# A change to a kernel

A Trainium2 kernel in Tile for eight cores. Each change is traced through the code before it is run; then its result is given, and at the end why.

## The inputs

From the reference program:

~~~python
kernel_name = 'mk_recurrent_d1_jaxref_r2_92911a'
~~~

The reference program's inputs, by name, type and shape, before any split over the cores:

~~~text
L0_attn_x: bfloat16 [4, 1024, 1024]
L0_attn_Wq: bfloat16 [1024, 1024]
L0_attn_Wk: bfloat16 [256, 1024]
L0_attn_Wv: bfloat16 [256, 1024]
L0_attn_Wo: bfloat16 [1024, 1024]
L0_ffn_in_gamma: bfloat16 [1024]
L0_ffn_in_beta: bfloat16 [1024]
L0_ffn_agg_w: bfloat16 [1024, 1024]
L0_ffn_agg_b: bfloat16 [1024]
L0_ffn_pn_gamma: bfloat16 [1024]
L0_ffn_pn_beta: bfloat16 [1024]
L0_ffn_d1_w: bfloat16 [1024, 4096]
L0_ffn_d1_b: bfloat16 [4096]
L0_ffn_d2_w: bfloat16 [4096, 1024]
L0_ffn_d2_b: bfloat16 [1024]
L0_ffn_bc_w: bfloat16 [1024, 1024]
L0_ffn_bc_b: bfloat16 [1024]
L0_ffn_gate_w: bfloat16 [1024, 1024]
L0_ffn_gate_b: bfloat16 [1024]
L0_ffn_out_gamma: bfloat16 [1024]
L0_ffn_out_beta: bfloat16 [1024]
~~~

## The kernel

This version passes the check below.

~~~python
import numpy as np
import concourse.bass as bass
import concourse.tile as tile
from concourse import mybir
from concourse.masks import make_identity
from concourse.libnrt import (
    PhysicalAddress,
    get_dma_mask_from_physical,
    logical_to_physical_core_id,
)
F32 = mybir.dt.float32
BF16 = mybir.dt.bfloat16
AF = mybir.ActivationFunctionType
OP = mybir.AluOpType
AX = mybir.AxisListType
ENG = mybir.EngineType
ALL8 = ("core_a", "core_b", "hbm")
GROUPS = [list(range(8))]
def input_shard_spec():
    return {
        "L0_attn_x": (("core_a", "core_b"), None, None),
        "L0_attn_Wq": ("hbm", None),
        "L0_attn_Wk": ("hbm", None),
        "L0_attn_Wv": ("hbm", None),
        "L0_attn_Wo": ("hbm", None),
        "L0_ffn_agg_w": (None, "hbm"),
        "L0_ffn_agg_b": ("hbm",),
        "L0_ffn_d1_w": (None, ALL8),
        "L0_ffn_d1_b": (ALL8,),
        "L0_ffn_d2_w": (ALL8, None),
        "L0_ffn_bc_w": (None, "hbm"),
        "L0_ffn_bc_b": ("hbm",),
        "L0_ffn_gate_w": (None, "hbm"),
        "L0_ffn_gate_b": ("hbm",),
        "L0_ffn_out_gamma": ("hbm",),
        "L0_ffn_out_beta": ("hbm",),
    }
def route(arm, rank):
    lg = arm.logical
    dst = logical_to_physical_core_id(lg - lg % 8 + rank, arm.node_id_4, trn_type="TRN2")
    pa = PhysicalAddress.from_phys(dst)
    return pa, get_dma_mask_from_physical(arm.pa.phys, dst)
def bits(mask):
    return bin(mask).count("1")
def pick(mask, n):
    out, got = 0, 0
    for e in range(16):
        if mask >> e & 1 and got < n:
            out |= 1 << e
            got += 1
    return out
def kernel(tc, ins, outs):
    nc = tc.nc
    out = outs[0]
    i = {k.replace("L0_attn_", "").replace("L0_ffn_", ""): v for k, v in ins.items()}
    i = {k: v[:] for k, v in i.items()}
    x = i["x"]
    x = x.rearrange("b t c -> (b t) c")
    V, S, G, T, SP = nc.vector, nc.scalar, nc.gpsimd, nc.tensor, nc.sync
    eye = nc.inline_tensor(
        np.repeat(np.repeat(np.eye(4, dtype=np.float32), 2, axis=0)[:, None, :], 128, axis=1), name="eye4"
    )
    gat = nc.dram_tensor("gat", [4, 1024, 1024], BF16)
    from contextlib import ExitStack
    with ExitStack() as es:
        pool = lambda name, bufs=1: es.enter_context(tc.sbuf_pool(name=name, bufs=bufs))
        const, work = pool("const"), pool("work", 2)
        pp = es.enter_context(tc.psum_pool(name="ps", bufs=1))
        NC = 4
        r_agg = const.tile([4, 8, 128], F32, name="r_agg")
        r_d2 = [const.tile([32, 8, 128], BF16, name=f"r_d2_{k}") for k in range(4)]
        yo = [const.tile([128, 4, 256], BF16, name=f"yo{c}") for c in range(NC)]
        r_st = [const.tile([128, 2, 2], F32, name=f"r_st{c}") for c in range(NC)]
        cc = es.enter_context(
            tc.collective(
                replica_groups=GROUPS,
                shared_outs=[r_agg[:]] + [r[:] for r in r_d2] + [t[:] for t in yo] + [t[:] for t in r_st] + [gat[:]],
                sems=5 + 2 * NC + 8,
            )
        )
        s_agg, s_d2, s_st = cc.sems[0], cc.sems[1:5], cc.sems[5 : 5 + NC]
        s_y, s_out = cc.sems[5 + NC : 5 + 2 * NC], cc.sems[5 + 2 * NC : 13 + 2 * NC]
        pid = SP.partition_id()
        h = pid & 1
        xt = const.tile([128, 8, 1024], BF16, name="xt", tag="xt")
        xv = x.rearrange("(t p) c -> p t c", p=128)
        wq_n = const.tile([128, 4, 1024], BF16, name="wq_n", tag="natA")
        wk_n = const.tile([128, 1024], BF16, name="wk_n")
        wv_n = const.tile([128, 1024], BF16, name="wv_n")
        wo_n = const.tile([128, 4, 2, 512], BF16, name="wo_n")
        gw = const.tile([128, 8, 512], BF16, name="gw")
        aw = const.tile([128, 8, 512], BF16, name="aw", tag="natB")
        d1 = const.tile([128, 8, 512], BF16, name="d1")
        d2 = const.tile([128, 4, 1024], BF16, name="d2")
        bw = const.tile([128, 8, 512], BF16, name="bw")
        xh = const.tile([128, 8, 512], BF16, name="xh")
        kp = lambda w: w.rearrange("(k p) o -> p k o", p=128)
        gam = const.tile([128, 512], BF16, name="gam")
        bet = const.tile([128, 512], BF16, name="bet")
        rowv = lambda a: a.rearrange("(o f) -> o f", o=1)
        held = []
        def ld(o, in_):
            d = SP.dma_start(out=o, in_=in_)
            if held:
                tc.add_manual_dep(d.ins, held[0].ins.name, mybir.DependencyInfo(mybir.DependencyClass.Sync, mybir.DependencyReason.DATA), reason="keep the DMA queues short for the send")
            return d
        def load(o, in_, n):
            step = 8 // n
            for k in range(0, 8, step):
                ld(o[:, k : k + step], in_[:, k : k + step])
        def ld_x(t):
            ld(xt[:, t, :], xv[:, t, :])
        xr8 = const.tile([8, 128], BF16, name="xr8")
        ld(xr8[:], x[1023, :].rearrange("(k p) -> k p", p=128))
        load(aw[:], kp(i["agg_w"]), 4)
        ld_x(0)
        ld_x(1)
        ld(wk_n[:], i["Wk"])
        ld_x(2)
        ld_x(3)
        ld(wv_n[:], i["Wv"])
        wqv = i["Wq"].rearrange("(o p) c -> p o c", p=128)
        for o in range(4):
            ld(wq_n[:, o, :], wqv[:, o, :])
        def loads2():
            load(d1[:], kp(i["d1_w"]), 4)
            for o in range(4):
                ld(d2[:, o, :], kp(i["d2_w"])[:, o, :])
            for t in range(4, 8):
                ld_x(t)
        def loads3():
            load(gw[:], kp(i["gate_w"]), 4)
            load(bw[:], kp(i["bc_w"]), 4)
            for t in range(0, 8, 2):
                ld(xh[:, t : t + 2, :], xv[:, t : t + 2, bass.ds(h * 512, 512)])
            ld(gam[:], rowv(i["out_gamma"]).broadcast_to([128, 512]))
            ld(bet[:], rowv(i["out_beta"]).broadcast_to([128, 512]))
            wov = i["Wo"].rearrange("(o p) c -> p o c", p=128)
            for o in range(0, 4, 2):
                ld(wo_n[:, o : o + 2, 0, :], wov[:, o : o + 2, bass.ds(h * 512, 512)])
                ld(wo_n[:, o : o + 2, 1, :], wov[:, o : o + 2, bass.ds(512 - h * 512, 512)])
        sel = const.tile([128, 4], F32, name="sel")
        SP.dma_start(out=sel[:], in_=eye[bass.ds(pid, 1), :, :].rearrange("o p f -> (o p) f"))
        prm = const.tile([48, 128], BF16, name="prm")
        row = 0
        at = {}
        for nm in ["in_gamma", "in_beta", "agg_b", "pn_gamma", "pn_beta", "d1_b", "d2_b"]:
            n = i[nm].shape[0] // 128
            S.dma_start(out=prm[row : row + n, :], in_=i[nm].rearrange("(k p) -> k p", p=128))
            at[nm] = (row, n)
            row += n
        gb = const.tile([1, 512], BF16, name="gb")
        bcb = const.tile([1, 512], BF16, name="bcb")
        rowv = lambda a: a.rearrange("(o f) -> o f", o=1)
        S.dma_start(out=gb[:], in_=rowv(i["gate_b"]))
        S.dma_start(out=bcb[:], in_=rowv(i["bc_b"]))
        nh = const.tile([128, 8], F32, name="nh")
        V.memset(nh[:], -0.5)
        ident = const.tile([128, 128], BF16, name="ident")
        make_identity(nc, ident[:])
        ident4 = const.tile([4, 4], F32, name="ident4")
        V.tensor_copy(out=ident4[:], in_=ident[0:4, 0:4])
        inv_n = const.tile([128, 128], F32, name="inv_n")
        V.memset(inv_n[:], 1.0 / 1024)
        ones_b = const.tile([1, 128], BF16, name="ones_b")
        V.memset(ones_b[:], 1.0)
        m_band0 = const.tile([128, 128], BF16, name="m_band0")
        V.memset(m_band0[:], 1.0)
        G.affine_select(out=m_band0[:], in_=m_band0[:], pattern=[[-1, 128]], compare_op=OP.is_gt, fill=0.0, base=0, channel_multiplier=1)
        G.memset(m_band0[0:4, :], 1.0)
        def ps_s(shape, dt, name):
            return pp.tile(shape, dt, tag="S", bufs=2, name=name)
        def ps_acc(shape, dt, name):
            return pp.tile(shape, dt, tag="acc", bufs=2, name=name)
        def ps_mm(shape, dt, name):
            return pp.tile(shape, dt, tag="mm", bufs=1, name=name)
        def ps_ch(shape, dt, name):
            return pp.tile(shape, dt, tag="ch", bufs=1, name=name)
        ptp = ps_ch([128, 48], BF16, "ptp")
        T.transpose(ptp[:], prm[:, :], ident[0:48, 0:48])
        prmT = const.tile([128, 48], F32, name="prmT")
        V.tensor_copy(out=prmT[:], in_=ptp[:])
        P = lambda nm: prmT[:, at[nm][0] : at[nm][0] + at[nm][1]]
        perblk = lambda a, n: a.rearrange("p (k o) -> p k o", o=1).broadcast_to([128, a.shape[1], n])
        xnT = const.tile([128, 8, 1024], BF16, name="xnT")
        mr = const.tile([128, 8, 2], F32, name="mr")
        flip = [0]
        def evac(o, in_):
            flip[0] ^= 1
            if flip[0]:
                V.tensor_copy(out=o, in_=in_)
            else:
                S.copy(out=o, in_=in_)
        def ln_tile(t):
            st = work.tile([128, 2, 6], F32, name="st")
            for k in range(2):
                V.bn_stats(out=st[:, k, :], in_=xt[:, t, k * 512 : k * 512 + 512])
            V.bn_aggr(out=mr[:, t, :], in_=st[:])
            V.tensor_scalar(out=mr[:, t, 1:2], in0=mr[:, t, 1:2], scalar1=1e-5, scalar2=None, op0=OP.add)
            G.tensor_tensor(out=mr[:, t, 1:2], in0=mr[:, t, 1:2], in1=nh[:, 0:1], op=OP.pow)
            xn_t = work.tile([128, 1024], BF16, name="xn_t")
            V.tensor_scalar(out=xn_t[:], in0=xt[:, t, :], scalar1=mr[:, t, 0:1], scalar2=mr[:, t, 1:2], op0=OP.subtract, op1=OP.mult)
            ps = ps_s([128, 8, 128], BF16, "tps")
            for k in range(8):
                T.transpose(ps[:, k, :], xn_t[:, k * 128 : k * 128 + 128], ident[:])
            S.copy(out=xnT[:, :, t * 128 : t * 128 + 128], in_=ps[:])
        def w_tr(src, dst):
            ps = ps_s([128, 8, 128], BF16, "tps")
            for k in range(8):
                T.transpose(ps[:, k, :], src(k), ident[:])
            evac(dst, ps[:])
        wkT = const.tile([128, 8, 128], BF16, name="wkT")
        wvT = const.tile([128, 8, 128], BF16, name="wvT")
        wqT = const.tile([128, 8, 4, 2, 64], BF16, name="wqT")
        woT = const.tile([128, 2, 4, 512], BF16, name="woT")
        th2 = const.tile([128, 2, 8, 4], F32, name="th2")
        th = th2[:, 0]
        def chain_ln(t2, n, dst, eps, twice=False):
            V.tensor_tensor(out=t2[:, 1], in0=t2[:, 0], in1=t2[:, 0], op=OP.mult)
            ps = ps_ch([128, 16 * n], F32, "cps")
            T.matmul(ps[:], lhsT=inv_n[:], rhs=t2.rearrange("p a k b -> p (a k b)"), start=True, stop=True)
            sm = work.tile([128, 2, n], F32, name=f"sm_{n}")
            V.tensor_reduce(out=sm[:], in_=ps[:].rearrange("p (a k b) -> p a b k", a=2, k=8), axis=AX.X, op=OP.add)
            m2 = work.tile([128, n], F32, name=f"m2_{n}")
            V.tensor_tensor(out=m2[:], in0=sm[:, 0], in1=sm[:, 0], op=OP.mult)
            if twice:
                V.tensor_tensor(out=m2[:], in0=sm[:, 1], in1=m2[:], op=OP.subtract)
                V.tensor_scalar(out=m2[:], in0=m2[:], scalar1=1.0 + eps[1], scalar2=eps[0] * eps[1], op0=OP.mult, op1=OP.add)
            else:
                V.scalar_tensor_tensor(out=m2[:], in0=sm[:, 1], scalar=eps, in1=m2[:], op0=OP.add, op1=OP.subtract)
            G.tensor_tensor(out=m2[:], in0=m2[:], in1=nh[:, 0:n], op=OP.pow)
            V.tensor_tensor(out=dst, in0=t2[:, 0], in1=sm[:, 0].rearrange("p (o b) -> p o b", o=1).broadcast_to([128, 8, n]), op=OP.subtract)
            return m2
        chain = []
        def stage(gap, cost):
            return lambda f: chain.append((gap, cost, f))
        def stats_mm(t2, n):
            V.tensor_tensor(out=t2[:, 1], in0=t2[:, 0], in1=t2[:, 0], op=OP.mult)
            ps = ps_ch([128, 16 * n], F32, "cps")
            T.matmul(ps[:], lhsT=inv_n[:], rhs=t2.rearrange("p a k b -> p (a k b)"), start=True, stop=True)
            sm = work.tile([128, 2, n], F32, name=f"sm_{n}")
            V.tensor_reduce(out=sm[:], in_=ps[:].rearrange("p (a k b) -> p a b k", a=2, k=8), axis=AX.X, op=OP.add)
            m2 = work.tile([128, n], F32, name=f"m2_{n}")
            V.tensor_tensor(out=m2[:], in0=sm[:, 0], in1=sm[:, 0], op=OP.mult)
            return sm, m2
        bcol = lambda a, k: a.rearrange("p (o b) -> p o b", o=1).broadcast_to([128, k, a.shape[1]])
        xl2 = const.tile([128, 2, 8, 1], F32, name="xl2")
        xz = const.tile([128, 8, 1], F32, name="xz")
        xln = const.tile([128, 8, 1], BF16, name="xln")
        identf = const.tile([128, 128], F32, name="identf")
        G.tensor_copy(out=identf[:], in_=ident[:])
        @stage(0.0, 0.1)
        def _():
            xps = ps_ch([128, 8], BF16, "xps")
            T.transpose(xps[:], xr8[:], ident[0:8, 0:8])
            V.tensor_copy(out=xl2[:, 0, :, 0], in_=xps[:])
        @stage(0.6, 0.2)
        def _():
            sm, m2 = stats_mm(xl2[:], 1)
            V.tensor_tensor(out=m2[:], in0=sm[:, 1], in1=m2[:], op=OP.subtract)
            V.tensor_scalar(out=m2[:], in0=m2[:], scalar1=1.0 + 1e-6, scalar2=1e-11, op0=OP.mult, op1=OP.add)
            G.tensor_tensor(out=m2[:], in0=m2[:], in1=nh[:, 0:1], op=OP.pow)
            V.tensor_tensor(out=xz[:], in0=xl2[:, 0], in1=bcol(sm[:, 0], 8), op=OP.subtract)
            V.scalar_tensor_tensor(out=xz[:], in0=xz[:], scalar=m2[:, 0:1], in1=perblk(P("in_gamma"), 1), op0=OP.mult, op1=OP.mult)
            V.tensor_tensor(out=xln[:], in0=xz[:], in1=perblk(P("in_beta"), 1), op=OP.add)
        asb = const.tile([128, 4], F32, name="asb")
        @stage(1.8, 0.8)
        def _():
            aps = ps_ch([128, 4], F32, "aps")
            for m in range(4):
                for k in range(8):
                    T.matmul(aps[:, m : m + 1], lhsT=aw[:, k, m * 128 : m * 128 + 128], rhs=xln[:, k, :], start=k == 0, stop=k == 7)
            V.tensor_tensor(out=asb[:], in0=aps[:], in1=P("agg_b"), op=OP.add)
        atb = const.tile([4, 128], F32, name="atb")
        @stage(0.4, 0.3)
        def _():
            ats = ps_ch([4, 128], F32, "ats")
            T.transpose(ats[:], asb[:], identf[:])
            V.tensor_copy(out=atb[:], in_=ats[:])
            inc = cc.remote_dma_broadcast_einops(r_agg[:], atb[:], remote_sem=s_agg, repeat="R p f -> S p R f")
            held[:] = [cc.last_trigger]
            loads2()
            held[:] = []
            cc.wait_inc(s_agg, inc, acquire=[r_agg[:]])
        pnb = const.tile([128, 8], BF16, name="pnb")
        d1b = const.tile([128, 4], F32, name="d1b")
        @stage(5.0, 0.3)
        def _():
            tps = ps_ch([128, 8, 4], F32, "thp")
            for r in range(8):
                T.matmul(tps[:, r, :], lhsT=r_agg[:, r, :], rhs=ident4[:], start=True, stop=True)
            V.tensor_copy(
                out=th.rearrange("p (h m) b -> p h m b", h=2),
                in_=tps[:].rearrange("p (b h) m -> p h m b", h=2),
            )
        def chain_step(step):
            tz = work.tile([128, 8, 4], F32, name="tzc")
            tT = work.tile([128, 8, 4], BF16, name="tT")
            rstd = []
            @stage(0.6, 0.25)
            def _():
                sm, m2 = stats_mm(th2[:], 4)
                V.tensor_tensor(out=tz[:], in0=th, in1=bcol(sm[:, 0], 8), op=OP.subtract)
                V.tensor_tensor(out=tT[:], in0=tz[:], in1=perblk(P("pn_gamma"), 4), op=OP.mult)
                V.scalar_tensor_tensor(out=m2[:], in0=sm[:, 1], scalar=1e-6, in1=m2[:], op0=OP.add, op1=OP.subtract)
                G.tensor_tensor(out=m2[:], in0=m2[:], in1=nh[:, 0:4], op=OP.pow)
                V.tensor_tensor(out=th, in0=th, in1=perblk(P("d2_b"), 4), op=OP.add)
                rstd.append(m2)
            if step == 0:
                @stage(0.3, 0.8)
                def _():
                    V.tensor_copy(out=pnb[:], in_=P("pn_beta"))
                    fps = ps_mm([128, 4], F32, "fps")
                    for m in range(4):
                        for k in range(8):
                            T.matmul(fps[:, m : m + 1], lhsT=d1[:, k, m * 128 : m * 128 + 128], rhs=pnb[:, k : k + 1], start=k == 0, stop=k == 7)
                    V.tensor_tensor(out=d1b[:], in0=fps[:], in1=P("d1_b"), op=OP.add)
            hg = work.tile([128, 4, 4], BF16, name="hg")
            @stage(0.9, 0.8)
            def _():
                hps = ps_ch([128, 4, 4], F32, "hps")
                for m in range(4):
                    for k in range(8):
                        T.matmul(hps[:, m, :], lhsT=d1[:, k, m * 128 : m * 128 + 128], rhs=tT[:, k, :], start=k == 0, stop=k == 7)
                hs = work.tile([128, 4, 4], F32, name="hs")
                V.tensor_tensor(out=hs[:], in0=hps[:], in1=bcol(rstd[0][:], 4), op=OP.mult)
                V.tensor_tensor(out=hs[:], in0=hs[:], in1=perblk(d1b[:], 4), op=OP.add)
                S.activation(out=hg[:], in_=hs[:], func=AF.Gelu)
            ob = work.tile([32, 128], BF16, name="ob")
            o32 = work.tile([128, 32], BF16, name="o32")
            @stage(1.3, 0.8)
            def _():
                ops = ps_ch([128, 8, 4], F32, "ops")
                for n in range(8):
                    for m in range(4):
                        T.matmul(ops[:, n, :], lhsT=d2[:, m, n * 128 : n * 128 + 128], rhs=hg[:, m, :], start=m == 0, stop=m == 3)
                V.tensor_copy(out=o32[:], in_=ops[:].rearrange("p n b -> p (n b)"))
            @stage(0.4, 0.1)
            def _():
                tp2 = ps_ch([32, 128], BF16, "tp2")
                T.transpose(tp2[:], o32[:], ident[:])
                V.tensor_copy(out=ob[:], in_=tp2[:])
                inc = cc.remote_dma_broadcast_einops(r_d2[step][:], ob[:], remote_sem=s_d2[step], repeat="R p f -> S p R f")
                if step == 0:
                    held[:] = [cc.last_trigger]
                    loads3()
                    held[:] = []
                cc.wait_inc(s_d2[step], inc, acquire=[r_d2[step][:]])
            @stage(4.7, 0.3)
            def _():
                rps = ps_ch([128, 8, 4], F32, "rps")
                for r in range(8):
                    T.matmul(rps[:].rearrange("p n b -> p (n b)"), lhsT=r_d2[step][:, r, :], rhs=ident[0:32, 0:32], start=r == 0, stop=r == 7)
                V.tensor_tensor(out=th, in0=rps[:], in1=th, op=OP.add)
        for step in range(4):
            chain_step(step)
        BCh = const.tile([128, 512], BF16, name="BCh")
        @stage(1.3, 2.4)
        def _():
            tsel = const.tile([128, 8, 4], F32, name="tsel")
            V.tensor_tensor(out=tsel[:], in0=th, in1=sel[:].rearrange("p (o b) -> p o b", o=1).broadcast_to([128, 8, 4]), op=OP.mult)
            town = const.tile([128, 8], F32, name="town")
            V.tensor_reduce(out=town[:], in_=tsel[:], axis=AX.X, op=OP.add)
            trep = const.tile([128, 8, 128], BF16, name="trep")
            V.tensor_copy(out=trep[:], in_=perblk(town[:], 128))
            bps = ps_ch([128, 512], F32, "bps")
            for k in range(8):
                T.matmul(bps[:], lhsT=trep[:, k, :], rhs=bw[:, k, :], start=k == 0, stop=False)
            T.matmul(bps[:], lhsT=ones_b[:], rhs=bcb[:], start=False, stop=True)
            V.tensor_scalar(out=BCh[:], in0=bps[:], scalar1=0.5, scalar2=None, op0=OP.mult)
            for c in range(NC):
                gate_u(2 * c)
                stats(c)
            clock["bc"] = True
        kT = const.tile([128, 1024], BF16, name="kT")
        qT = const.tile([128, 4, 1024], BF16, name="qT")
        va = const.tile([128, 8, 2, 65], BF16, name="va")
        G.memset(va[:], 1.0)
        vs = const.tile([128, 2, 65], BF16, name="vs")
        G.memset(vs[:], 0.0)
        def proj_k(c):
            ps = ps_mm([128, 512], F32, "kps")
            for k in range(8):
                T.matmul(ps[:], lhsT=wkT[:, k, :], rhs=xnT[:, k, c * 512 : c * 512 + 512], start=k == 0, stop=k == 7)
            S.copy(out=kT[:, c * 512 : c * 512 + 512], in_=ps[:])
        def proj_v(c):
            ps = ps_mm([128, 4, 2, 64], F32, "vps")
            for t in range(4):
                for k in range(8):
                    T.matmul(ps[:, t], lhsT=xnT[:, k, (c * 4 + t) * 128 : (c * 4 + t) * 128 + 128], rhs=wvT[:, k, :], start=k == 0, stop=k == 7)
            S.copy(out=va[:, c * 4 : c * 4 + 4, :, 0:64], in_=ps[:])
            if c == 0:
                G.tensor_copy(out=vs[0:4], in_=va[0:4, 0])
        def proj_q(c, o):
            ps = ps_mm([128, 512], F32, "qps")
            for k in range(8):
                T.matmul(ps[:], lhsT=wqT[:, k, o, :, :].rearrange("p a d -> p (a d)"), rhs=xnT[:, k, c * 512 : c * 512 + 512], start=k == 0, stop=k == 7)
            evac(qT[:, o, c * 512 : c * 512 + 512], ps[:])
        def wq_tr(ob):
            ps = ps_s([128, 8, 128], BF16, "tps")
            for k in range(8):
                T.transpose(ps[:, k, :], wq_n[:, ob, k * 128 : k * 128 + 128], ident[:])
            o0, half = (2 * ob) % 4, ob // 2
            evac(wqT[:, :, o0 : o0 + 2, half, :], ps[:].rearrange("p k (a d) -> p k a d", a=2))
        yn = [const.tile([128, 2, 4, 128], BF16, name=f"yn{c}") for c in range(NC)]
        yT = [const.tile([128, 4, 256], BF16, name=f"yT{c}") for c in range(NC)]
        rl = const.tile([128, NC, 4, 4], F32, name="rl")
        def segments(c):
            t0 = 2 * c
            seg = []
            for kb in range(max(0, t0 - 4), t0 + 2):
                qs = [t for t in (t0, t0 + 1) if kb <= t <= kb + 4]
                seg.append((kb, qs[0], len(qs), False))
            qs = [t for t in (t0, t0 + 1) if t >= 5]
            if qs:
                seg.append((0, qs[0], len(qs), True))
            seg.sort(key=lambda s: -s[2])
            groups = []
            for s in seg:
                for g in groups:
                    if sum(x[2] for x in g) + s[2] <= 4:
                        g.append(s)
                        break
                else:
                    groups.append([s])
            return groups
        def attention(c, o):
            groups = segments(c)
            left = [sum(1 for g in groups for s in g if s[1] <= t < s[1] + s[2]) for t in (2 * c, 2 * c + 1)]
            st = {"begun": False}
            units = []
            def scores(grp):
                n = sum(s[2] for s in grp) * 128
                sc = ps_s([128, 2, 512], F32, "sc")
                pos = 0
                for kb, t0, nt, sink in grp:
                    for e in range(2):
                        T.matmul(sc[:, e, pos : pos + nt * 128], lhsT=kT[e * 64 : e * 64 + 64, kb * 128 : kb * 128 + 128], rhs=qT[e * 64 : e * 64 + 64, o, t0 * 128 : (t0 + nt) * 128], start=True, stop=True)
                    pos += nt * 128
                pt = work.tile([128, 2, 512], BF16, name="pt", bufs=4)
                S.activation(out=pt[:, :, 0:n], in_=sc[:, :, 0:n], func=AF.Exp, scale=0.125)
                pos = 0
                for kb, t0, nt, sink in grp:
                    for t in range(t0, t0 + nt):
                        blk = pt[:, :, pos : pos + 128]
                        if sink:
                            pass
                        elif t == kb:
                            G.affine_select(out=blk, in_=blk, pattern=[[0, 2], [1, 128]], compare_op=OP.is_ge, fill=0.0, base=0, channel_multiplier=-1)
                        elif t == kb + 4 and kb == 0:
                            G.tensor_tensor(out=blk, in0=blk, in1=m_band0[:].rearrange("p (o f) -> p o f", o=1).broadcast_to([128, 2, 128]), op=OP.mult)
                        elif t == kb + 4:
                            G.affine_select(out=blk, in_=blk, pattern=[[0, 2], [-1, 128]], compare_op=OP.is_gt, fill=0.0, base=0, channel_multiplier=1)
                        pos += 128
                st[id(grp)] = pt
            def values(grp, last):
                if not st["begun"]:
                    st["acc"] = ps_acc([128, 2, 2, 65], F32, "acc")
                acc, pt = st["acc"], st[id(grp)]
                pos = 0
                for kb, t0, nt, sink in grp:
                    for t in range(t0, t0 + nt):
                        tt = t - 2 * c
                        left[tt] -= 1
                        for e in range(2):
                            rhs = vs[:, e, :] if sink else va[:, kb, e, :]
                            T.matmul(acc[:, tt, e, :], lhsT=pt[:, e, pos : pos + 128], rhs=rhs, start=not st["begun"], stop=left[tt] == 0, skip_group_check=True)
                            st["begun"] = True
                        pos += 128
                if last:
                    r = rl[:, c, o, :].rearrange("p (t e) -> p t e", t=2)
                    V.reciprocal(out=r, in_=acc[:, :, :, 64])
                    V.tensor_tensor(
                        out=yn[c][:, :, o, :].rearrange("p t (e d) -> p t e d", e=2),
                        in0=acc[:, :, :, 0:64],
                        in1=r.rearrange("p t (e x) -> p t e x", x=1).broadcast_to([128, 2, 2, 64]), op=OP.mult)
            for gi, grp in enumerate(groups):
                n = sum(s[2] for s in grp)
                units.append((0.2 + n * 0.08, lambda grp=grp: scores(grp), 0.1 + n * 0.11, lambda grp=grp, last=gi == len(groups) - 1: values(grp, last)))
            return units
        def y_exchange(c):
            ps = ps_mm([128, 4, 2, 128], BF16, "yps")
            for o in range(4):
                for t in range(2):
                    T.transpose(ps[:, o, t, :], yn[c][:, t, o, :], ident[:])
            V.tensor_copy(out=yT[c][:], in_=ps[:].rearrange("p o t q -> p o (t q)"))
            for arm in tc.SwitchCoreId([ENG.Pool]):
                pa, mask = route(arm, (arm.logical % 8) ^ 1)
                cc.remote_dma(yo[c][:], yT[c][:], remote_sem=s_y[c], pid=pa.pnc, routing_id=pa.rid, dma_engine_mask=mask)
            cc.wait_inc(s_y[c], 16, acquire=[yo[c][:]])
        uq = const.tile([128, 2, 8, 512], BF16, name="uq", tag="xt")
        u, xq = uq[:, 0], uq[:, 1]
        st2 = const.tile([128, 8, 2], F32, name="st2")
        sg = u
        def gate_mm(t):
            ps = ps_mm([128, 512], F32, "gps")
            for k in range(8):
                T.matmul(ps[:], lhsT=xnT[:, k, t * 128 : t * 128 + 128], rhs=gw[:, k, :], start=k == 0, stop=False)
            T.matmul(ps[:], lhsT=ones_b[:], rhs=gb[:], start=False, stop=True)
            S.activation(out=sg[:, t, :], in_=ps[:], func=AF.Tanh, scale=0.5)
            V.tensor_scalar(out=sg[:, t, :], in0=sg[:, t, :], scalar1=1.0, scalar2=None, op0=OP.add)
        pair = lambda a: a.rearrange("p (o f) -> p o f", o=1).broadcast_to([128, 2, 512])
        def gate_u(t):
            ut = u[:, t : t + 2, :]
            V.tensor_tensor(out=ut, in0=ut, in1=pair(BCh[:]), op=OP.mult)
            V.tensor_tensor(out=ut, in0=ut, in1=xq[:, t : t + 2, :], op=OP.add)
            for tt in (t, t + 1):
                st = work.tile([128, 6], F32, name="st6")
                V.bn_stats(out=st[:], in_=u[:, tt, :])
                V.bn_aggr(out=st2[:, tt, :], in_=st[:])
        def stats(c):
            s2 = slice(2 * c, 2 * c + 2)
            for arm in tc.SwitchCoreId([ENG.Pool]):
                pa, mask = route(arm, (arm.logical % 8) ^ 1)
                cc.remote_dma(r_st[c][:], st2[:, s2, :], remote_sem=s_st[c], pid=pa.pnc, routing_id=pa.rid, dma_engine_mask=mask)
            cc.wait_inc(s_st[c], 16, acquire=[r_st[c][:]])
            own, oth = st2[:, s2, :], r_st[c]
            V.tensor_tensor(out=mu[:, s2], in0=own[:, :, 0], in1=oth[:, :, 0], op=OP.add)
            V.tensor_scalar(out=mu[:, s2], in0=mu[:, s2], scalar1=0.5, scalar2=None, op0=OP.mult)
            V.tensor_tensor(out=df[:, s2], in0=own[:, :, 0], in1=oth[:, :, 0], op=OP.subtract)
            V.tensor_tensor(out=df[:, s2], in0=df[:, s2], in1=df[:, s2], op=OP.mult)
            V.tensor_tensor(out=rs[:, s2], in0=own[:, :, 1], in1=oth[:, :, 1], op=OP.add)
            V.tensor_scalar(out=rs[:, s2], in0=rs[:, s2], scalar1=0.5, scalar2=1e-6, op0=OP.mult, op1=OP.add)
            V.scalar_tensor_tensor(out=rs[:, s2], in0=df[:, s2], scalar=0.25, in1=rs[:, s2], op0=OP.mult, op1=OP.add)
            G.tensor_tensor(out=rs[:, s2], in0=rs[:, s2], in1=nh[:, 0:2], op=OP.pow)
        mu = const.tile([128, 8], F32, name="mu")
        rs = const.tile([128, 8], F32, name="rs")
        df = const.tile([128, 8], F32, name="df")
        def g_tile(t):
            for tt in (t, t + 1):
                V.tensor_scalar(out=u[:, tt, :], in0=u[:, tt, :], scalar1=mu[:, tt : tt + 1], scalar2=rs[:, tt : tt + 1], op0=OP.subtract, op1=OP.mult)
            ut = u[:, t : t + 2, :]
            V.tensor_tensor(out=ut, in0=ut, in1=pair(gam[:]), op=OP.mult)
            V.tensor_tensor(out=ut, in0=ut, in1=pair(bet[:]), op=OP.add)
            tz = work.tile([128, 2, 512], BF16, name="tz", bufs=1)
            S.activation(out=tz[:], in_=ut, func=AF.Tanh)
            V.scalar_tensor_tensor(out=ut, in0=tz[:], scalar=1.0, in1=ut, op0=OP.add, op1=OP.mult)
        osb = const.tile([128, 8, 512], BF16, name="outsb", tag="natB")
        wo_p = const.tile([128, 4, 2, 4, 2, 64], BF16, name="wo_p", tag="natA")
        def wo_tr(ob, s):
            G.tensor_copy(out=wo_p[:, ob, s], in_=wo_n[:, ob, s, :].rearrange("p (a o d) -> p o a d", a=2, d=64))
            ps = ps_mm([128, 4, 128], BF16, "wops")
            for o in range(4):
                T.transpose(ps[:, o, :], wo_p[:, ob, s, o, :, :].rearrange("p a d -> p (a d)"), ident[:])
            evac(woT[:, s, :, ob * 128 : ob * 128 + 128], ps[:])
        def out_proj(t):
            ps = ps_mm([128, 512], F32, "sps")
            c, tt = t // 2, t % 2
            for s in range(2):
                y = (yT if s == 0 else yo)[c]
                for o in range(4):
                    T.matmul(ps[:], lhsT=y[:, o, tt * 128 : tt * 128 + 128], rhs=woT[:, s, o, :], start=s == 0 and o == 0, stop=s == 1 and o == 3)
            V.tensor_tensor(out=u[:, t, :], in0=ps[:], in1=u[:, t, :], op=OP.mult)
            V.tensor_tensor(out=osb[:, t, :], in0=u[:, t, :], in1=xh[:, t, :], op=OP.add)
            send_out(t)
        def send_out(t):
            rows = slice(t * 128, t * 128 + 128)
            src = osb[:, t, :]
            dst = lambda ap, b, h: ap[b, rows, h * 512 : h * 512 + 512]
            for arm in tc.SwitchCoreId([ENG.Pool, ENG.SP]):
                r = arm.logical % 8
                if r:
                    pa, mask = route(arm, 0)
                    cc.remote_dma(dst(gat, r // 2, r % 2), src, remote_sem=s_out[t], pid=pa.pnc, routing_id=pa.rid, dma_engine_mask=pick(mask, 8))
                else:
                    SP.dma_start(out=dst(out, 0, 0), in_=src)
                    cc.wait_inc(s_out[t], 56, acquire=[gat[:, rows, :]])
                    SP.dma_start(out=dst(out, 0, 1), in_=dst(gat, 0, 1))
                    for b in range(1, 4):
                        SP.dma_start(out=out[b, rows, :], in_=gat[b, rows, :])
        def att(c):
            for o in range(4):
                attention(c, o)
            y_exchange(c)
        clock = {"t": 0.0, "chain": 0.0, "bc": False}
        def step_chain():
            while chain and clock["chain"] + chain[0][0] <= clock["t"]:
                gap, cost, f = chain.pop(0)
                f()
                clock["t"] += cost
                clock["chain"] = clock["t"]
        def run(cost, f, *a):
            step_chain()
            f(*a)
            clock["t"] += cost
        def finish_chain():
            while chain:
                clock["t"] = max(clock["t"], clock["chain"] + chain[0][0])
                step_chain()
        def gate_pre(t):
            gate_mm(t)
            V.tensor_scalar(out=xq[:, t, :], in0=xh[:, t, :], scalar1=mr[:, t, 0:1], scalar2=mr[:, t, 1:2], op0=OP.subtract, op1=OP.mult)
        def halve():
            V.tensor_scalar(out=gam[:], in0=gam[:], scalar1=0.5, scalar2=None, op0=OP.mult)
            V.tensor_scalar(out=bet[:], in0=bet[:], scalar1=0.5, scalar2=None, op0=OP.mult)
        def mix(att, work_, ratio):
            prev, debt = None, 0.0
            pending = list(work_)
            for cs, fs, cv, fv in att:
                run(cs, fs)
                debt += (cs + cv) * ratio
                while pending and debt > 0 and ready(pending[0]):
                    c_, f_, a_ = pending.pop(0)[:3]
                    run(c_, f_, *a_)
                    debt -= c_
                if prev:
                    run(prev[0], prev[1])
                prev = (cv, fv)
            if prev:
                run(prev[0], prev[1])
            return pending
        def ready(w):
            return len(w) < 4 or clock["bc"]
        with tc.manual_schedule(engines={ENG.PE}):
            run(0.0, lambda: None)
            for t in range(2):
                run(0.9, ln_tile, t)
            run(0.9, w_tr, lambda k: wk_n[:, k * 128 : k * 128 + 128], wkT[:])
            for t in range(2, 4):
                run(0.9, ln_tile, t)
            run(2.2, proj_k, 0)
            run(0.9, w_tr, lambda k: wv_n[:, k * 128 : k * 128 + 128], wvT[:])
            run(2.0, proj_v, 0)
            for ob in range(4):
                run(0.9, wq_tr, ob)
            for o in range(4):
                run(2.2, proj_q, 0, o)
            for t in range(4, 8):
                run(0.9, ln_tile, t)
            run(2.2, proj_k, 1)
            run(2.0, proj_v, 1)
            A = lambda c: [u_ for o in range(4) for u_ in attention(c, o)]
            fin = lambda c: [(0.0, lambda: None, 0.6, lambda: y_exchange(c))]
            b1 = [(2.2, proj_q, (1, o)) for o in range(4)]
            b1 += [(2.4, gate_pre, (t,)) for t in range(8)]
            b1 += [(0.0, halve, ())]
            b1 += [(0.4, wo_tr, (ob, s_)) for ob in range(4) for s_ in range(2)]
            for w in mix(A(0) + fin(0) + A(1) + fin(1), b1, 3.2):
                run(*w[:2], *w[2])
            finish_chain() if False else None
            def o_unit(t):
                if t % 2 == 0:
                    g_tile(t)
                out_proj(t)
            b2 = [(2.2, o_unit, (t,), True) for t in range(4)]
            rest = mix(A(2) + fin(2) + A(3) + fin(3), b2, 0.55)
            finish_chain()
            for w in rest:
                run(w[0], w[1], *w[2])
            for t in range(4, 8):
                run(2.2, o_unit, t)
~~~

## The check

Each version is built for the chip and then run in the instruction-level simulator with its race detector on. The run must end, and the outputs must be finite and agree with the reference within bounds. A version can fail by a data race, a semaphore race, a deadlock, NaN or inf, wrong values, a read of memory that it has not written, or a refusal by the build. The simulator fills memory that was never written with NaN and refuses most reads of bytes that still belong to an earlier tile. Tile gives a tile its slot at its first write; tiles of one tag take their slots in the order in which the code first writes them, while other ready work may be reordered; a deadlock over slots is found when the kernel is built. The race detector takes semaphore waits and drains, with what follows from them, as order. Queue order serves between TensorE's matmuls and transposes, except in the row-tile case below; on another engine it does not order a compute instruction's write after an earlier compute instruction's read, whatever the distance. It also counts as data races, when nothing orders them, two engines on one PSUM bank and 32-partition quadrant, reads included; two matmuls from different row tiles of one tiling mode into one bank and quadrant; and two Pool instructions in which different Q7 cores both read or both write the same 16 partitions, the cores being counted from each operand's start partition. A wait on an engine's compute instruction covers its earlier compute instructions. Most reads of SBUF or PSUM bytes last written under another tensor's name are refused, padding included.

## Change 1, to the kernel above

~~~diff
--- before.py
+++ after.py
@@ -112,9 +112,9 @@
             ld(xt[:, t, :], xv[:, t, :])
         xr8 = const.tile([8, 128], BF16, name="xr8")
         ld(xr8[:], x[1023, :].rearrange("(k p) -> k p", p=128))
-        load(aw[:], kp(i["agg_w"]), 4)
         ld_x(0)
         ld_x(1)
+        load(aw[:], kp(i["agg_w"]), 4)
         ld(wk_n[:], i["Wk"])
         ld_x(2)
         ld_x(3)
@@ -174,6 +174,10 @@
             return pp.tile(shape, dt, tag="acc", bufs=2, name=name)
         def ps_mm(shape, dt, name):
             return pp.tile(shape, dt, tag="mm", bufs=1, name=name)
+        alt = {"on": True, "k": 0}
+        def ps_b(shape, dt, name):
+            alt["k"] ^= 1
+            return ps_acc(shape, dt, name) if alt["on"] and alt["k"] else ps_mm(shape, dt, name)
         def ps_ch(shape, dt, name):
             return pp.tile(shape, dt, tag="ch", bufs=1, name=name)
         ptp = ps_ch([128, 48], BF16, "ptp")
@@ -379,12 +383,12 @@
         vs = const.tile([128, 2, 65], BF16, name="vs")
         G.memset(vs[:], 0.0)
         def proj_k(c):
-            ps = ps_mm([128, 512], F32, "kps")
+            ps = ps_b([128, 512], F32, "kps")
             for k in range(8):
                 T.matmul(ps[:], lhsT=wkT[:, k, :], rhs=xnT[:, k, c * 512 : c * 512 + 512], start=k == 0, stop=k == 7)
             S.copy(out=kT[:, c * 512 : c * 512 + 512], in_=ps[:])
         def proj_v(c):
-            ps = ps_mm([128, 4, 2, 64], F32, "vps")
+            ps = ps_b([128, 4, 2, 64], F32, "vps")
             for t in range(4):
                 for k in range(8):
                     T.matmul(ps[:, t], lhsT=xnT[:, k, (c * 4 + t) * 128 : (c * 4 + t) * 128 + 128], rhs=wvT[:, k, :], start=k == 0, stop=k == 7)
@@ -392,7 +396,7 @@
             if c == 0:
                 G.tensor_copy(out=vs[0:4], in_=va[0:4, 0])
         def proj_q(c, o):
-            ps = ps_mm([128, 512], F32, "qps")
+            ps = ps_b([128, 512], F32, "qps")
             for k in range(8):
                 T.matmul(ps[:], lhsT=wqT[:, k, o, :, :].rearrange("p a d -> p (a d)"), rhs=xnT[:, k, c * 512 : c * 512 + 512], start=k == 0, stop=k == 7)
             evac(qT[:, o, c * 512 : c * 512 + 512], ps[:])
@@ -493,7 +497,7 @@
         st2 = const.tile([128, 8, 2], F32, name="st2")
         sg = u
         def gate_mm(t):
-            ps = ps_mm([128, 512], F32, "gps")
+            ps = ps_b([128, 512], F32, "gps")
             for k in range(8):
                 T.matmul(ps[:], lhsT=xnT[:, k, t * 128 : t * 128 + 128], rhs=gw[:, k, :], start=k == 0, stop=False)
             T.matmul(ps[:], lhsT=ones_b[:], rhs=gb[:], start=False, stop=True)
@@ -539,12 +543,12 @@
         wo_p = const.tile([128, 4, 2, 4, 2, 64], BF16, name="wo_p", tag="natA")
         def wo_tr(ob, s):
             G.tensor_copy(out=wo_p[:, ob, s], in_=wo_n[:, ob, s, :].rearrange("p (a o d) -> p o a d", a=2, d=64))
-            ps = ps_mm([128, 4, 128], BF16, "wops")
+            ps = ps_b([128, 4, 128], BF16, "wops")
             for o in range(4):
                 T.transpose(ps[:, o, :], wo_p[:, ob, s, o, :, :].rearrange("p a d -> p (a d)"), ident[:])
-            evac(woT[:, s, :, ob * 128 : ob * 128 + 128], ps[:])
+            S.copy(out=woT[:, s, :, ob * 128 : ob * 128 + 128], in_=ps[:])
         def out_proj(t):
-            ps = ps_mm([128, 512], F32, "sps")
+            ps = ps_b([128, 512], F32, "sps")
             c, tt = t // 2, t % 2
             for s in range(2):
                 y = (yT if s == 0 else yo)[c]
@@ -572,7 +576,8 @@
             for o in range(4):
                 attention(c, o)
             y_exchange(c)
-        clock = {"t": 0.0, "chain": 0.0, "bc": False}
+        COST = {}
+        clock = {"t": 0.0, "chain": 0.0, "bc": False, "n": 0}
         def step_chain():
             while chain and clock["chain"] + chain[0][0] <= clock["t"]:
                 gap, cost, f = chain.pop(0)
@@ -582,70 +587,58 @@
         def run(cost, f, *a):
             step_chain()
             f(*a)
-            clock["t"] += cost
-        def finish_chain():
-            while chain:
-                clock["t"] = max(clock["t"], clock["chain"] + chain[0][0])
-                step_chain()
+            clock["t"] += COST.get(clock["n"], cost)
+            clock["n"] += 1
         def gate_pre(t):
             gate_mm(t)
             V.tensor_scalar(out=xq[:, t, :], in0=xh[:, t, :], scalar1=mr[:, t, 0:1], scalar2=mr[:, t, 1:2], op0=OP.subtract, op1=OP.mult)
         def halve():
             V.tensor_scalar(out=gam[:], in0=gam[:], scalar1=0.5, scalar2=None, op0=OP.mult)
             V.tensor_scalar(out=bet[:], in0=bet[:], scalar1=0.5, scalar2=None, op0=OP.mult)
-        def mix(att, work_, ratio):
+        def o_unit(t):
+            if t % 2 == 0:
+                g_tile(t)
+            out_proj(t)
+        def mix(att, work_):
+            total = sum(u_[0] + u_[2] for u_ in att)
+            ratio = sum(w[0] for w in work_) / total
             prev, debt = None, 0.0
             pending = list(work_)
             for cs, fs, cv, fv in att:
                 run(cs, fs)
                 debt += (cs + cv) * ratio
-                while pending and debt > 0 and ready(pending[0]):
-                    c_, f_, a_ = pending.pop(0)[:3]
-                    run(c_, f_, *a_)
-                    debt -= c_
+                while pending and debt > 0:
+                    w = pending.pop(0)
+                    run(*w)
+                    debt -= w[0]
                 if prev:
-                    run(prev[0], prev[1])
+                    run(*prev)
                 prev = (cv, fv)
-            if prev:
-                run(prev[0], prev[1])
-            return pending
-        def ready(w):
-            return len(w) < 4 or clock["bc"]
+            run(*prev)
+            for w in pending:
+                run(*w)
+        A = lambda c: [u_ for o in range(4) for u_ in attention(c, o)] + [(0.0, lambda: None, 0.6, lambda: y_exchange(c))]
+        wtr = lambda w_n, dst: (0.9, w_tr, lambda k: w_n[:, k * 128 : k * 128 + 128], dst[:])
         with tc.manual_schedule(engines={ENG.PE}):
-            run(0.0, lambda: None)
-            for t in range(2):
-                run(0.9, ln_tile, t)
-            run(0.9, w_tr, lambda k: wk_n[:, k * 128 : k * 128 + 128], wkT[:])
-            for t in range(2, 4):
-                run(0.9, ln_tile, t)
+            run(1.0, ln_tile, 0)
+            run(1.0, ln_tile, 1)
+            run(*wtr(wk_n, wkT))
+            run(1.0, ln_tile, 2)
+            run(1.0, ln_tile, 3)
+            run(*wtr(wv_n, wvT))
             run(2.2, proj_k, 0)
-            run(0.9, w_tr, lambda k: wv_n[:, k * 128 : k * 128 + 128], wvT[:])
             run(2.0, proj_v, 0)
             for ob in range(4):
                 run(0.9, wq_tr, ob)
             for o in range(4):
                 run(2.2, proj_q, 0, o)
-            for t in range(4, 8):
-                run(0.9, ln_tile, t)
-            run(2.2, proj_k, 1)
-            run(2.0, proj_v, 1)
-            A = lambda c: [u_ for o in range(4) for u_ in attention(c, o)]
-            fin = lambda c: [(0.0, lambda: None, 0.6, lambda: y_exchange(c))]
-            b1 = [(2.2, proj_q, (1, o)) for o in range(4)]
-            b1 += [(2.4, gate_pre, (t,)) for t in range(8)]
-            b1 += [(0.0, halve, ())]
-            b1 += [(0.4, wo_tr, (ob, s_)) for ob in range(4) for s_ in range(2)]
-            for w in mix(A(0) + fin(0) + A(1) + fin(1), b1, 3.2):
-                run(*w[:2], *w[2])
-            finish_chain() if False else None
-            def o_unit(t):
-                if t % 2 == 0:
-                    g_tile(t)
-                out_proj(t)
-            b2 = [(2.2, o_unit, (t,), True) for t in range(4)]
-            rest = mix(A(2) + fin(2) + A(3) + fin(3), b2, 0.55)
-            finish_chain()
-            for w in rest:
-                run(w[0], w[1], *w[2])
+            alt["on"] = False
+            mix(A(0) + A(1), [(0.9, ln_tile, t) for t in range(4, 8)] + [(2.2, proj_k, 1), (2.0, proj_v, 1)] + [(2.2, proj_q, 1, o) for o in range(4)])
+            mix(A(2), [(2.4, gate_pre, t) for t in range(8)] + [(0.0, halve)] + [(0.4, wo_tr, ob, s_) for ob in range(4) for s_ in range(2)])
+            while chain and not clock["bc"]:
+                clock["t"] = max(clock["t"], clock["chain"] + chain[0][0])
+                step_chain()
+            mix(A(3), [(2.2, o_unit, t) for t in range(4)])
+            alt["on"] = True
             for t in range(4, 8):
                 run(2.2, o_unit, t)
~~~

### Trace

1. The hunks, in order.
 - Load order: `load(aw[:], kp(i["agg_w"]), 4)` moves behind `ld_x(0)` and `ld_x(1)`.
 - New `ps_b`: alternates between PSUM tags `acc` (bufs 2) and `mm` (bufs 1) while `alt["on"]`.
 - `proj_k`, `proj_v`, `proj_q`, `gate_mm`, `wo_tr`, `out_proj` take `ps_b`; `wo_tr` evacuates with `S.copy` only.
 - `clock` gains `n`; `COST = {}`; `finish_chain` and `ready` go.
 - `mix` derives its own ratio and runs all leftovers.
 - The emission order is rewritten: `ln_tile(4..7)`, `proj_k(1)`, `proj_v(1)` and `proj_q(1,o)` go into a mix with A(0)+A(1). All `gate_pre`, `halve` and `wo_tr` go into a mix with A(2). The chain is then drained, A(3) is mixed with `o_unit` 0..3, and 4..7 follow.

2. Load order. `aw` is first read in the `aps` chain stage, traced after all the initial loads, so the writer still precedes the reader. `osb` shares `natB` and is first written in `out_proj`, much later. This closes.

3. PSUM. `S` holds [128,2,512] F32, 4 KiB, so 2 banks x 2 = 4; `acc` 2; `mm` 1; `ch` 1: 8 banks. A `ps_b` tile on `acc` is at most 512 F32 = 2 KiB, one bank, so the total stays 8. Can an `acc` tile from a projection be held while attention waits on it? Each is evacuated inside its own function, and `alt["on"] = False` stands before the first attention. `S.copy` from a bf16 PSUM tile into SBUF is a legal read: the Trainium skill (PSUM page) allows ScalarE reads of any dtype. This closes.

4. `COST.get(clock["n"], cost)` with an empty dict is the given cost, so clock times can be computed by hand. After each stage `clock["chain"] = clock["t"]`, and every later gap is positive, so one `run` fires at most one stage.

5. First trips, t after each run:
 - ln 0 fires `xps` (t 0.1), ends 1.1. ln 1 fires the xln stage, chain 1.3, ends 2.3.
 - `wkT` ends 3.2. ln 2 fires `aps` (1.3+1.8=3.1), chain 4.0, ends 5.0.
 - ln 3 fires the send with `loads2()` (4.4), chain 5.3, ends 6.3.
 - `wvT` 7.2, proj_k 9.4, proj_v 11.4.
 - wq 0 fires `thp` (10.3), wq 1 the step 0 stats, wq 2 `fps`, wq 3 `hps`; t = 17.15, chain 16.25.
 - proj_q 0 ends 19.35; proj_q 1 fires `ops`; proj_q 2 fires the send with `loads3()`, chain 22.45; proj_q 3 ends 26.85.

 Is `xt[4..7]` loaded before `ln_tile(4)`, and `gw`, `xh`, `wo_n` before `gate_pre`? Yes: `loads2` and `loads3` are both traced before the first mix.

6. First mix. A(0) has one group of n=3 per `o` (0.44 + 0.43); A(1) groups of n=4 (0.52 + 0.54) and n=3. Total 12.4 with the two exchanges, work 16.6, ratio 1.339. Following `debt`:
 - ln 4 fires `rps` of step 0 (27.15), chain 27.59. ln 5 fires step 1's stats, chain 28.74.
 - Step 1's remaining stages leave chain at 30.44, 32.58, 33.11 and, for `rps`, 38.25.
 - Step 2's leave it at 39.45, 42.25, 46.29, 46.93 and 52.31.
 - Step 3's first four leave it at 55.20, 57.06, 60.06 and 60.59.
 - The mix ends at t = 62.6. ln 4..7, `proj_k(1)`, `proj_v(1)` and all four `proj_q(1,o)` have run.

 A(0) and A(1) touch key blocks 0..3 and queries 0..3 only, all from `c=0` projections. A(2) starts with `c=1` complete. `xt`'s last reader, ln 7, precedes the first write of `uq`. These close.

7. Second mix. A(2) has groups n = 4, 4, 3 per `o`, 2.99 each; four `o` plus 0.6 give 12.56. Work is 8x2.4 + 8x0.4 = 22.4, ratio 1.783. Pending chain: step 3's `rps`, due at 60.59+4.7 = 65.29, then the `BCh` stage, `@stage(1.3, 2.4)`.
 - Unit 1: scores to 63.12, debt 1.89, `gate_pre(0)` to 65.52, debt -0.51.
 - Unit 2: `run` fires `rps`, chain 65.82; scores to 66.34; debt 1.38; `gate_pre(1)`: the BC stage is due at 67.12 > 66.34, so not yet; t = 68.74, debt -1.02.
 - `run(*prev)`: 67.12 <= 68.74, so the BC stage fires here.

 Question: have all eight `gate_pre` been traced? Only t = 0 and 1 have.

8. What the BC stage does: `for c in range(NC): gate_u(2 * c); stats(c)`. For c=0, `u[:, 0:2]` and `xq[:, 0:2]` are written. For c=1 the first instruction is `V.tensor_tensor(out=ut, in0=ut, in1=pair(BCh[:]), op=OP.mult)` with `ut = u[:, 2:4, :]`. The only earlier writer of `u[:, 2]` would be `S.activation(out=sg[:, t, :], ...)` in `gate_mm(2)`, not yet traced; `xq[:, 2:4]` likewise. Could Tile order it correctly anyway? Dependencies follow the traced accesses, so `gate_mm(2)` becomes a later writer behind this read. `uq` takes the slot of `xt` (`tag="xt"`, bufs 1), so those bytes were last written under the name `xt`: a read the check refuses.

9. Does the old code share the fault, which would make the count suspect? Its ratio of 3.2 front-loads the gates, and eight further runs precede its mix. The same hand count there gives the last `rps` chain at 73.87, BC due at 75.17, and `gate_pre(7)` started at about 74.93, with BC firing just after it. So the old order is narrowly right, and the new one is six gates short. A slip of a few tenths cannot repair that: `gate_pre(7)` needs 16.8 of debt, about three quarters through A(2).

10. Remaining places. `while chain and not clock["bc"]` guards only the lower side: it makes BC precede A(3) and does not make it follow the gates. `ready` had guarded only `o_unit`. `halve` precedes every `g_tile`. In `wo_tr`, `wo_p` follows the last `wq_n` read. No slot cycle appears: the BC stage's PE work needs `bw`, `bcb` and `trep`, all available.

11. Weighing. The early BC stage is fixed at trace time, so it occurs on every schedule. Its first effect is VectorE reading `u[:, 2:4]`, bytes not written under `uq` and still holding `xt`'s data. Wrong values from the later overwrite by `gate_pre(2..7)` would come only after that. The forecast is a refused read.

Verdict before the run: it reads memory that it has not written, or goes out of bounds (chance of passing: 3 in 100).

### Result

The version read memory that it had not written, or went out of bounds.

~~~text
concourse.bass_interp.WorkerFailure: Worker process crashed during simulation: 1 (exit code 1), 2 (exit code 1), 3 (exit code 1), 4 (exit code 1), 6 (exit code 1), 7 (exit code 1)
Worker 1 raised RuntimeError: Attempt to read data for sbuf tensor uq_237 (id: 93) accessed memory that's potentially conflicting with
- xt_121 (line 85, id: 19)
(The other workers' errors are in this exception's `raised`, and on stderr.)
~~~

## Trying a fix

Steps 7 and 8 found this: worker 1's refused `uq_237` access conflicts with `xt_121`, the earlier holder of tag `xt`. The repair can hold the last chain stage until eight `gate_pre` calls are traced; a gate in `step_chain` does so whatever the costs.

~~~diff
--- before.py
+++ after.py
@@ -578,7 +578,7 @@
             y_exchange(c)
         COST = {}
-        clock = {"t": 0.0, "chain": 0.0, "bc": False, "n": 0}
+        clock = {"t": 0.0, "chain": 0.0, "bc": False, "n": 0, "gates": 0}
         def step_chain():
-            while chain and clock["chain"] + chain[0][0] <= clock["t"]:
+            while chain and (len(chain) > 1 or clock["gates"] == 8) and clock["chain"] + chain[0][0] <= clock["t"]:
                 gap, cost, f = chain.pop(0)
                 f()
@@ -593,4 +593,5 @@
             gate_mm(t)
             V.tensor_scalar(out=xq[:, t, :], in0=xh[:, t, :], scalar1=mr[:, t, 0:1], scalar2=mr[:, t, 1:2], op0=OP.subtract, op1=OP.mult)
+            clock["gates"] += 1
         def halve():
             V.tensor_scalar(out=gam[:], in0=gam[:], scalar1=0.5, scalar2=None, op0=OP.mult)
~~~

The `BCh` stage is the last entry of `chain`, so it now fires at the first `run` after `gate_pre(7)`, with all of `u` and `xq` written. The drain loop ends, because the second mix runs every leftover and the count is 8 by then. No tile is added. The remaining risk is a second fault in the new order, such as the output sends mixed into A(3); their operands are traced earlier, so a pass is likely. Chance of passing: 82 in 100.

The patched version passed the check.

The run confirms that holding the `BCh` stage until `clock["gates"]` is 8 removes the refused read; the patched version was not run on a chip. It cures the fault and leaves every hunk in place. It gives up the stage's early start: the `bps` matmuls need no gate, yet they wait in trace order behind all eight. The loop over `gate_u` and `stats` could be released pair by pair instead. No hunk was tested alone.

## Why change 1 failed

The deciding rule is the check's: most reads of SBUF or PSUM bytes last written under another tensor's name are refused, and VectorE's read of `u[:, 2:4]` here is one of them. Before the change only the modelled costs protected these lines, since `gate_pre(7)` was traced just ahead of the stage; no condition tied the two.

On a chip. A chip would be harmed too (not run): by the code, `gate_u(2)` would use old `x` values, and `gate_mm(2)` would later overwrite its product.

The trace in hindsight. The forecast was right, and for the real cause; steps 7 and 8 decided it.

Step 9 is false in "eight further runs precede its mix": after `proj_q(0, o)` the old order has six, `ln_tile` 4 to 7, `proj_k(1)` and `proj_v(1)`.

Step 8 is false in "The only earlier writer of `u[:, 2]`": `gate_mm` writes it twice, by `S.activation` and then by `V.tensor_scalar` adding 1.0. Both come too late, so the finding stands.

The patched version changes only when the last stage may fire, and it passes, which bears out that the missing guard was the fault.

To carry over. When work units are moved past a stage that fires on a modelled clock, recompute when that stage fires and check that every tile it reads has been written in trace order by then. Here that order rested on a margin of 0.24 in the cost model, not on a test of the gates.
